# A change to a kernel

A Trainium2 kernel in raw Bass. Each change is traced through the code before it is run; then its result is given, and at the end why.

## The inputs

From the reference program:

~~~python
kernel_name = 'mk_metaformer_d2_conv_nchw128_r4_ab1854'
~~~

The reference program's inputs, by name, type and shape:

~~~text
x: float32 [2, 32, 64, 64]
L0_conv_e0b0c1: float32 [32, 32, 3, 3]
L0_conv_e0b0c2: float32 [32, 32, 3, 3]
L0_conv_e0b1c1: float32 [32, 32, 3, 3]
L0_conv_e0b1c2: float32 [32, 32, 3, 3]
L0_conv_e1b0c1: float32 [32, 32, 3, 3]
L0_conv_e1b0c2: float32 [32, 32, 3, 3]
L0_conv_e1b0ds: float32 [32, 32, 1, 1]
L0_conv_e1b1c1: float32 [32, 32, 3, 3]
L0_conv_e1b1c2: float32 [32, 32, 3, 3]
L0_conv_e2b0c1: float32 [32, 32, 3, 3]
L0_conv_e2b0c2: float32 [32, 32, 3, 3]
L0_conv_e2b0ds: float32 [32, 32, 1, 1]
L0_conv_e2b1c1: float32 [32, 32, 3, 3]
L0_conv_e2b1c2: float32 [32, 32, 3, 3]
L0_conv_dec0w: float32 [32, 32, 2, 2]
L0_conv_dec1w: float32 [32, 32, 2, 2]
L0_ffn_gate_w: float32 [16, 32]
L0_ffn_gate_b: float32 [16]
L0_ffn_weight1: float32 [16, 33, 128]
L0_ffn_weight2: float32 [16, 129, 32]
L1_conv_Wv: float32 [32, 32]
L1_conv_bv: float32 [32]
L1_conv_Wom: float32 [32, 108]
L1_conv_bom: float32 [108]
L1_conv_Wo: float32 [32, 32]
L1_conv_gamma: float32 [32]
L1_conv_beta: float32 [32]
L1_conv_Wc: float32 [32, 32]
L1_ffn_gate_w: float32 [16, 32]
L1_ffn_gate_b: float32 [16]
L1_ffn_weight1: float32 [16, 33, 128]
L1_ffn_weight2: float32 [16, 129, 32]
~~~

## The kernel

This version passes the check below. Parts that the changes do not touch are left out, as marked.

~~~python
import itertools
from contextlib import ExitStack
import numpy as np
import concourse.bass as bass
from concourse import mybir
F32 = mybir.dt.float32
I32 = mybir.dt.int32
ALU = mybir.AluOpType
ACT = mybir.ActivationFunctionType
AX_X = mybir.AxisListType.X
NI, C, HW = 2, 32, 64
R = 4
NY = HW // R
COLS = NI * NY * HW
BANK = 512
NQ = COLS // BANK
EXP, TOPK, HID = 16, 8, 128
TOK = 1024
LOW = -3.0e38
FAR = 1.0e30
G, K, CG = 4, 9, 8
SHIFT0 = -65
NSHIFT = 130
SPAN = 8
MAX_SPANS = (NSHIFT + SPAN - 1) // SPAN
MAX_PAIRS = NSHIFT // 2 + 1
MIN_TURNS = 2
TOP_SHIFT = NSHIFT - 1
SLOTS = K + 1
TAPS = K * HW
VROWS = HW + SPAN - 1
VN = VROWS * CG
PY = TOP_SHIFT + VROWS
PX = TOP_SHIFT + 6 + 1 + HW
PROW = PY * CG
PLANE = PX * PROW
NSTEPS = NSHIFT - 1
LEAD = 2
ZERO_REPEATS = 16
ZERO = NI * G * PLANE // (128 * ZERO_REPEATS)
BN_S = float(1.0 / np.sqrt(1.0 + 0.001))
S1 = ["e0b0c1", "e0b0c2", "e0b1c1", "e0b1c2", "e1b0c2", "e1b1c1", "e1b1c2", "e2b0c2", "e2b1c1", "e2b1c2"]
S2 = ["e1b0c1", "e2b0c1"]
DS = ["e1b0ds", "e2b0ds"]
DEC = ["dec0w", "dec1w"]
RAW3 = (len(S1) + len(S2)) * 288
RAWN = RAW3 + 2 * 32 + 2 * 128
def columns(*sizes):
    at, out = 0, {}
    for name, n in sizes:
        out[name] = (at, at + n)
        at += n
    return out, at
CONST, NCONST = columns(
# ... lines 55 to 58 left out
NCST = CONST["own_quarter"][0]
FIRST_CONST = CONST["row_mean"][0]
def constants():
    t = np.zeros((128, NCONST), np.float32)
    def put(name, a):
        lo, hi = CONST[name]
        t[:a.shape[0], lo:hi] = a
# ... lines 66 to 82 left out
    put("half", np.tile(np.eye(2).reshape(1, 4), (128, 1)))
# ... lines 84 to 89 left out
    put("steps", np.tile(np.concatenate([low, steps]), (128, 1)))
    put("shift", np.tile(-(SHIFT0 + np.arange(NSHIFT + 14)), (128, 1)))
    put("unit", np.stack([2 * p + 1, 2 * p, SPAN * p + SPAN - 1, SPAN * p], axis=1))
    put("bit", np.tile(2 ** np.arange(K), (128, 1)))
# ... lines 94 to 109 left out
def metaformer_kernel(nc, x, convw, gate_w, gate_b, w1, w2, w2b, wcat, wo, gamma, beta,
                      wct, consts, tap_table, bias_rows, out):
    with ExitStack() as ctx:
        def sb(name, shape, dt=F32):
            return ctx.enter_context(nc.sbuf_tensor(name, shape, dt))
        def sem(name):
            return ctx.enter_context(nc.semaphore(name))
        planes = nc.dram_tensor("planes", [NI * G * PLANE], F32, kind="Internal").ap()
        X = sb("X", [128, COLS])
# ... lines 119 to 132 left out
        arena = sb("arena", [128, 47240])
        def area(at, n):
            return arena[:, at:at + n]
        def const(name, parts=128):
            lo, hi = CONST[name]
            return cst[0:parts, lo:hi]
# ... lines 139 to 144 left out
        def skewed(at, size):
            nb, w = size // R + 1, size + 2
            n = NI * nb * w
            return tuple(area(a, n).rearrange("p (n y x) -> p n y x", n=NI, y=nb) for a in (at, at + n))
        A = [skewed(10176, 64), skewed(14664, 64), skewed(38000, 64)]
        B = [skewed(43564 + 1224 * i, 32) for i in range(3)]
        D = [skewed(26000 + 360 * i, 16) for i in range(3)]
# ... lines 152 to 154 left out
        SQ = area(21248, COLS)
        U = area(23296, COLS)
# ... lines 157 to 165 left out
        LG = area(34680, 1024)
# ... lines 167 to 171 left out
        FX = area(42888, 470)
# ... lines 173 to 177 left out
        OM = area(0, 108 * HW).rearrange("p (j y) -> p j y", y=HW)
        VAL4 = area(6912, 2048).rearrange("p (g y c) -> p g y c", g=G, c=CG)
        SMP = area(6912, 2048)
        HY = SPAN * SLOTS * HW
        hy = area(8960, 2 * HY)
        ax = area(19200, 4 * SLOTS * HW).rearrange("p (b j t) -> p b j t", b=2, j=2)
        SHT = U
        T2 = area(25344, COLS)
        VAL = area(27392, COLS)
# ... lines 187 to 206 left out
        psA = ctx.enter_context(nc.psum_tensor("psA", [128, COLS], F32))
        psW = ctx.enter_context(nc.psum_tensor("psW", [128, 2, BANK], F32))
        T0 = ctx.enter_context(nc.psum_tensor("T0", [128, BANK], F32))
        T1 = ctx.enter_context(nc.psum_tensor("T1", [128, BANK], F32))
# ... lines 211 to 235 left out
        d_seen, d_tr, d_spread, d_bc, d_rng, d_cmp = (sem("d_seen"), sem("d_tr"), sem("d_spread"), sem("d_bc"),
                                                      sem("d_rng"), sem("d_cmp"))
        d_cols, d_flat, d_words = sem("d_cols"), sem("d_flat"), sem("d_words")
        pads_zero, z_bank = sem("pads_zero"), sem("z_bank")
        hat_abs, hat_y, hy_ready, ax_ready, first_hats, first_used = (
            sem("hat_abs"), sem("hat_y"), sem("hy_ready"), sem("ax_ready"), sem("first_hats"), sem("first_used"))
        v_loaded = [sem("v_loaded0"), sem("v_loaded1")]
        p_ready, w_sum, w_zeroed, m_ready, acc_sum, pe_turn = (sem("p_ready"), sem("w_sum"), sem("w_zeroed"),
                                                               sem("m_ready"), sem("acc_sum"), sem("pe_turn"))
        act_turn, dve_turn, sp_turn = sem("act_turn"), sem("dve_turn"), sem("sp_turn")
# ... lines 246 to 250 left out
        def bank(t, q):
            return t[:, q * BANK:(q + 1) * BANK]
        def rows_of(t, q):
            return bank(t, q).rearrange("p (b x) -> p b x", x=HW)
        def block_rows(t, q):
            return t[:, :].rearrange("p (b n x) -> p n b x", n=NI, x=HW)[:, q // 2, NY // 2 * (q % 2):NY // 2 * (q % 2) + NY // 2]
        def windows(t, n, y0, ny, step=1, dx=0, w=None):
            w = w or t[0].shape[3] - 2
            x = slice(dx, dx + (w - 1) * step + 1, step)
            return (t[0][:, n, y0:y0 + (ny - 1) * step + 1:step, x],
                    t[1][:, n, y0 + 1:y0 + (ny - 1) * step + 2:step, x])
        CONVS = [("e0b0c1", A[0], A[1], None, None, 64), ("e0b0c2", A[1], A[2], A[0], None, 64),
# ... lines 263 to 267 left out
        CHUNKS, FIRST_CHUNK = [], []
# ... lines 269 to 272 left out
        def image_done(i, n):
            return FIRST_CHUNK[i] + (2 * n + 2 if CONVS[i][5] == 64 else n + 1)
        def psum_view(j):
            i, n, y0, ny = CHUNKS[j]
            size = CONVS[i][5]
            return bank(psA, j % NQ)[:, 0:ny * size].rearrange("p (y x) -> p y x", x=size)
# ... lines 279 to 285 left out
        W_ALL = 5 * 2 + 2 + 2 + 2 * R
        block = ctx.enter_context(nc.Block())
        OM_GROUPS = [(0, 3), (3, 3), (6, 3), (9, 3), (12, 3), (15, 1)]
        NOM = len(OM_GROUPS)
        OM_ACT = OM_DVE = 4 * NOM
        OWN_STEPS = 20
        def om_bank(i, r):
            return ln_bank(r) if i % 2 == 0 else bank(psA, r)
        def w_bank(b):
            return psA[:, 1024 * b:1024 * b + 1024].rearrange("p (n s y) -> p n s y", n=NI, s=SPAN)
        def acc_bank(g):
            return ln_bank(g)[:, 0:BANK]
        def offsets(axis, g):
            return OM[:, (axis * G + g) * K:(axis * G + g + 1) * K, :].rearrange("p k y -> p (k y)")
        def hold(eng, value, lo, hi, reg=None, at_least=None, at_most=None):
            reg = reg or eng.alloc_register(f"held{next(held)}")
            if at_most is None and at_least is None:
                eng.reg_mov(reg, value)
                return eng.snap(reg, min_val=lo, max_val=hi)
            raw_value = scratch_of(eng)
            eng.reg_mov(raw_value, value)
            if at_most is not None:
                eng.reg_alu(reg if at_least is None else raw_value, eng.snap(raw_value), at_most, op=ALU.min)
            if at_least is not None:
                eng.reg_alu(reg, eng.snap(raw_value), at_least, op=ALU.max)
            return eng.snap(reg, min_val=lo, max_val=hi)
        scratch = {}
        def scratch_of(eng):
            if eng not in scratch:
                scratch[eng] = eng.alloc_register(f"scratch{len(scratch)}")
            return scratch[eng]
        held = itertools.count()
        def registers(eng, *names):
            regs = {}
            for name in names:
                regs[name] = eng.alloc_register(name)
                eng.reg_mov(regs[name], 0)
            return regs
        def group_range(eng, g):
            lim = [(0, TOP_SHIFT), (0, TOP_SHIFT + 1), (0, TOP_SHIFT), (0, TOP_SHIFT + 1)]
            return [eng.value_load(ranges[0:1, 4 * g + i:4 * g + i + 1], min_val=lo, max_val=hi)
                    for i, (lo, hi) in enumerate(lim)]
        def turns(eng, xlo, xhi):
            wide = hold(eng, xhi - xlo + 4, 4 * MIN_TURNS, NSHIFT + 4, at_least=4 * MIN_TURNS)
            return hold(eng, wide >> 2, MIN_TURNS, MAX_PAIRS // 2, at_most=MAX_PAIRS // 2)
        def spans(eng, ylo, yhi):
            tall = hold(eng, yhi - ylo + SPAN, SPAN, NSHIFT + SPAN, at_least=SPAN)
            return hold(eng, tall >> 3, 1, MAX_SPANS, at_most=MAX_SPANS)
        def load(eng, reg, table, at):
            eng.reg_load(reg, table[0:1, bass.ds(at, 1)])
            return eng.snap(reg, min_val=0, max_val=(1 << 31) - 1)
        def tap_mask(eng, regs, g, ip, ic):
            x = load(eng, regs["word_a"], taps_x[:, g, :], ip)
            y = load(eng, regs["word_b"], taps_y[:, g, :], ic)
            eng.reg_alu(regs["mask"], x, y, op=ALU.bitwise_and)
            return eng.snap(regs["mask"], min_val=0, max_val=(1 << K) - 1)
        def row_steps(eng, regs, g, ip, ic):
            w = load(eng, regs["word_a"], rows_y[:, g, :], ip)
            first = hold(eng, (w & 255) - ic * SPAN, 0, SPAN - 1, reg=regs["row"], at_least=0, at_most=SPAN - 1)
            last = hold(eng, (w >> 8) - ic * SPAN, 1, SPAN, reg=regs["last"], at_most=SPAN, at_least=first + 1)
            twice = hold(eng, last - first + 1, 2, SPAN + 1, reg=regs["last"], at_least=2)
            count = hold(eng, twice >> 1, 1, SPAN // 2, reg=regs["rows"], at_least=1)
            first = hold(eng, first, 0, SPAN - 2, reg=regs["row"], at_most=SPAN - count * 2, at_least=0)
            return first, count
        def following(eng, regs, g, ic, nc, own, after):
            more = hold(eng, ic + 1 < nc, 0, 1, reg=regs["more"]) if g < G - 1 else None
            if g == G - 1:
                return g, own[0], hold(eng, own[1] + ic * SPAN + SPAN, 0, TOP_SHIFT, reg=regs["next_y"], at_most=TOP_SHIFT), ic + 1
            return (hold(eng, more * -1 + (g + 1), g, g + 1, reg=regs["next_g"]),
                    hold(eng, more * (own[0] - after[0]) + after[0], 0, TOP_SHIFT, reg=regs["next_x"]),
                    hold(eng, more * (own[1] + ic * SPAN + SPAN - after[1]) + after[1], 0, TOP_SHIFT, reg=regs["next_y"],
                         at_most=TOP_SHIFT), None)
        def load_ffn(sp, f):
            for i in range(4):
                sp.dma_start(W1g[32 * i:32 * i + 32], w1[f, i:EXP:4, 0:C, :].rearrange("a d h -> d a h"))\
                    .then_inc(ffn_in, 16)
            sp.dma_start(own, consts[:, NCST:]).then_inc(ffn_in, 16)
            for n in range(NI):
                sp.dma_start(W1b[16 * n:16 * n + 16], w1[f, :, C, :]).then_inc(ffn_in, 16)
            sp.dma_start(W2s, w2[f, :, 0:HID].rearrange("e h o -> h e o")).then_inc(ffn_in, 16)
            sp.dma_start(W2b, w2b[f]).then_inc(ffn_in, 16)
            sp.dma_start(gb, bass.AP(gate_b.tensor, f * EXP, [[0, 8], [1, EXP], [1, 1]])).then_inc(ffn_in, 16)
            for r in range(R):
                sp.dma_start(graw[32 * r:32 * r + 32, :], gate_w[f]).then_inc(ffn_in, 16)
        FFN_IN = 16 * (5 + NI + 3 + R)
        def dcn_sync(sp, l, regs):
# ... lines 372 to 375 left out
            else:
                for b in range(2):
                    sp.wait_ge(v_loaded[b], hold(sp, sp.snap(regs["units"]) * 16, 0, 1 << 20))
                    sp.sem_inc(sp_turn, 1)
            for n in range(NI):
# ... lines 381 to 383 left out
            sp.wait_ge(d_vst, 32 * (l + 1))
            sp.wait_ge(d_rng, l + 1)
            def load_rows(b, g, x, y):
                for j in range(2):
                    src = bass.AP(planes.tensor, g * PLANE + x * PROW + y * CG + j * PROW,
                                  [[PROW, HW], [G * PLANE, NI], [1, VN]])
                    sp.dma_start(Vt[64 * j:64 * j + 64, b], src).then_inc(v_loaded[b], 16)
            def weighed(g, ip, ic):
                _, count = row_steps(sp, regs, g, ip, ic)
                sp.reg_add(regs["steps"], regs["steps"], count * 2)
                sp.reg_add(regs["units"], regs["units"], 1)
                sp.wait_ge(m_ready, sp.snap(regs["steps"]))
# ... lines 396 to 416 left out
        def _(sp):
# ... lines 418 to 431 left out
            sp.dma_start(tap_lut[:, :], tap_table).then_inc(small_in, 16)
            sp.dma_start(vecs[:, 0:1], bass.AP(gamma.tensor, 0, [[0, R], [1, C], [1, 1]])).then_inc(small_in, 16)
            sp.dma_start(vecs[:, 1:2], bass.AP(beta.tensor, 0, [[0, R], [1, C], [1, 1]])).then_inc(small_in, 16)
            load_ffn(sp, 0)
            regs = registers(sp, "steps", "units", "word_a", "row", "last", "rows", "more", "next_g", "next_x", "next_y", "x")
# ... lines 437 to 449 left out
        def _(pool):
            for r in range(R):
                pool.dma_start(raw[32 * r:32 * r + 32, :], convw).then_inc(raw_in, 16)
            pool.memset(Tw, 0.0).then_inc(w_zero, 1)
            pool.memset(area(7616, 896), 0.0).then_inc(w_zero, 1)
            pool.memset(Dw, 0.0).then_inc(w_zero, 1)
            pool.wait_ge(w_zero, 3)
            pool.wait_ge(raw_in, 16 * R)
            made = [0]
            def scaled_copy(dst, src, by):
                if made[0]:
                    pool.wait_ge(w_ready, made[0])
                pool.tensor_scalar(dst, src, by, None, ALU.mult).then_inc(w_ready, 1)
                made[0] += 1
            for ri, at in ((0, 0), (1, 1), (2, 2), (3, -1)):
                for ro in range(2):
                    e = 1 - at + 2 * ro
                    if 0 <= e <= 2:
                        for v in range(2):
                            scaled_copy(S3[32 * ri:32 * ri + 32, 0, v, :, 32 * ro:32 * ro + 32],
                                        raw3[32 * ri:32 * ri + 32, len(S1) + v, :, e, :], BN_S)
            for v in range(2):
                scaled_copy(S3[96:128, 1, v, :, 32:64], raw3[96:128, len(S1) + v, :, 0, :], BN_S)
            for ro in range(2):
                rows = slice(64 * ro, 64 * ro + 32)
                scaled_copy(E3[rows, :, 32 * ro:32 * ro + 32], raw_ds[rows, :, :], BN_S)
            for ri in range(R):
                for v in range(2):
                    scaled_copy(D3[32 * ri:32 * ri + 32, v, ri // 2, :, (ri % 2) * 64:(ri % 2) * 64 + 64],
                                raw_up[32 * ri:32 * ri + 32, v], BN_S * BN_S)
            assert made[0] == W_ALL, made[0]
            pool.wait_ge(w_ready, made[0])
            pool.memset(zeros, 0.0).then_inc(zeroed, 1)
            pool.wait_ge(zeroed, 1)
            pool.dma_start(planes.rearrange("(p a w) -> p a w", p=128, a=ZERO_REPEATS),
                           zeros.rearrange("p (a w) -> p a w", a=1).broadcast_to([128, ZERO_REPEATS, ZERO]))\
                .then_inc(planes_zero, 16)
            regs = registers(pool, "halves", "spans", "next_g", "next_x", "next_y", "more")
            for l in range(2):
                pool.wait_ge(d_rng, l + 1)
                group = [group_range(pool, g) for g in range(G)]
                for g in range(G):
                    xlo, xhi, ylo, yhi = group[g]
                    after = (group[g + 1][0], group[g + 1][2]) if g < G - 1 else None
                    nc_ = spans(pool, ylo, yhi)
                    with pool.Fori(0, nc_) as ic:
                        pool.reg_add(regs["spans"], regs["spans"], 1)
                        to = hold(pool, (pool.snap(regs["spans"]) & 1) * HY, 0, HY)
                        ng, _, _, _ = following(pool, regs, g, ic, nc_, (xlo, ylo), after)
                        for half in range(2):
                            pool.reg_add(regs["halves"], regs["halves"], 1)
                            pool.wait_ge(hat_y, pool.snap(regs["halves"]))
                            h = hy[:, bass.ds(to + half * (HY // 2), HY // 2)].rearrange(
                                "p (s t) -> p s t", s=SPAN // 2)[:, :, 0:TAPS]
                            w = OM[:, :, :].rearrange("p j y -> p (j y)")[:, bass.ds((ng + 2 * G) * TAPS, TAPS)]
                            pool.tensor_tensor(h, h, w.rearrange("p (s t) -> p s t", s=1).broadcast_to(
                                [128, SPAN // 2, TAPS]), ALU.mult).then_inc(hy_ready, 1)
            pool.wait_ge(planes_zero, 16)
        BANDS = [[(0, 0, 2, 1), (1, 0, 2, 0), (2, 1, 2, 0), (3, 0, 1, 2)],
                 [(0, 1, 2, 0), (1, 0, 1, 2), (2, 0, 2, 1), (3, 0, 2, 0)]]
        def band(h, ri, lo, hi, e):
            rows = slice(32 * ri, 32 * ri + 32)
            return (T3[rows, h, :, :, 32 * lo:32 * hi].rearrange("p v k m -> p (v k) m"),
                    raw3[rows, 0:len(S1), :, e:e + hi - lo, :].rearrange("p v k e o -> p (v k) (e o)"))
        def banded_act(act):
            act.wait_ge(w_zero, 1)
            act.wait_ge(raw_in, 16 * R)
            for one in BANDS[0]:
                dst, src = band(0, *one)
                act.activation(dst, src, ACT.Copy, scale=BN_S).then_inc(t_ready, 1)
        def banded_dve(dve):
            dve.wait_ge(w_zero, 1)
            dve.wait_ge(raw_in, 16 * R)
            for one in BANDS[1]:
                dst, src = band(1, *one)
                dve.tensor_scalar(dst, src, BN_S, None, ALU.mult).then_inc(t_ready, 1)
        def ln_bank(q):
            return [psW[:, 0], psW[:, 1], T0, T1][q]
# ... lines 528 to 544 left out
        def ln_act(act, i, eps):
            for q in range(NQ):
                act.wait_ge(ln_cent, NQ * i + q + 1)
                act.activation(bank(SQ, q), bank(XCt, q), ACT.Square).then_inc(ln_sq, 1)
            for q in range(NQ):
                act.wait_ge(ln_var, NQ * i + q + 1)
                act.activation(ln_sd[:, 16 * q:16 * q + 16], ln_bank(q)[:, 0:16], ACT.Sqrt, bias=const(eps))\
                    .then_inc(ln_std, 1)
        def ln_dve(dve, i, src, ready, dst, after=None):
            for q in range(NQ):
                ready(dve, q)
# ... lines 556 to 564 left out
            for q in range(NQ):
                dve.wait_ge(ln_wide, NQ * i + q + 1)
                dve.tensor_tensor(dst(q), rows_of(XCt, q), rows_of(psA, q), ALU.mult).then_inc(ln_out, 1)
                if after is not None:
                    after(q)
        def x_loaded(eng, q):
            if q % 2 == 0:
                eng.wait_ge(x_in[q // 2], 16 * R)
        def x_updated(stage):
            return lambda eng, q: eng.wait_ge(x_upd, NQ * stage + q + 1)
# ... lines 575 to 577 left out
            def pair(ps, weights, moving, **flags):
                for h in range(2):
                    mm = pe.matmul(ps[64 * h:64 * h + 64], weights[h], moving[h], skip_group_check=True,
                                   tile_position=(0, 64 * h), **flags)
                return mm
# ... lines 583 to 634 left out
        def up_bank(q):
            return [bank(psA, 2), bank(psA, 3), psW[:, 0], psW[:, 1]][q]
        TOP, LAST = slice(0, 96), slice(96, 128)
        BOTTOM = ((slice(0, 32), 0), (slice(32, 64), 1), (slice(64, 96), 1), (slice(96, 128), 1))
# ... lines 639 to 653 left out
        def x0_below(dve):
            def after(q):
                n = q // 2
                if q % 2 == 0:
                    return
                for qq in (q - 1, q):
                    y0 = 8 * (qq % 2)
                    u = bank(U, qq).rearrange("p (y x) -> p y x", x=HW)
                    dve.wait_ge(ln_out, qq + 1)
                    for rows, dy in BOTTOM[1:]:
                        dve.tensor_copy(A[0][1][rows, n, y0 + dy:y0 + 8 + dy, 1:65], u[rows]).then_inc(x0_bot, 1)
            return after
        def unet_dve(dve):
            for j, (i, n, y0, ny) in enumerate(CHUNKS):
# ... lines 668 to 683 left out
                if 6 <= i <= 7:
# ... lines 685 to 687 left out
                    for rows, dy in ((TOP, 0), (LAST, 1)):
                        dve.scalar_tensor_tensor(out=dst[rows], in0=A[0][0][rows, m, y + dy:y + dy + 8, 1:65], scalar=BN_S,
                                                 in1=dst[rows], op0=ALU.mult, op1=ALU.add).then_inc(f0_added, 1)
            dve.wait_ge(f1_scaled, 4)
            for n in range(NI):
# ... lines 693 to 717 left out
        OB = FX[:, 396:460].rearrange("p (h o) -> p h o", h=2)
# ... lines 719 to 722 left out
        def ffn_pe(pe, f):
            pe.wait_ge(f_gw, f + 1)
            for pr in range(NQ):
                pe.wait_ge(ln_out, NQ * (1 if f == 0 else 3) + pr + 1)
                for h in range(2):
                    for r in range(R):
# ... lines 729 to 802 left out
        def ffn_dve(dve, f):
# ... lines 804 to 806 left out
            dve.tensor_tensor(Gh.rearrange("p h (a e) -> p h a e", a=2),
                              graw.rearrange("p (h a e) -> p h a e", h=1, a=1).broadcast_to([128, 2, 2, EXP]),
                              const("half").rearrange("p (h a e) -> p h a e", h=2, e=1).broadcast_to(
                                  [128, 2, 2, EXP]), ALU.mult).then_inc(f_gw, 1)
            dve.memset(Ee[:, TOK:TOK + 8], 0.0).then_inc(f_one, 1)
            dve.wait_ge(f_lg, f + 1)
# ... lines 813 to 817 left out
            dve.tensor_tensor(spread.rearrange("p (q j) -> p q j", q=4),
                              top8.rearrange("p (q j) -> p q j", q=1).broadcast_to([128, 4, 8]),
                              const("quarter").rearrange("p (q j) -> p q j", j=1).broadcast_to([128, 4, 8]),
                              ALU.mult).then_inc(f_ex, 1)
            dve.wait_ge(f_cand, f + 1)
            dve.tensor_copy(cand, cand_ps).then_inc(f_ct, 1)
# ... lines 824 to 830 left out
            dve.wait_ge(f_back, f + 1)
            dve.tensor_scalar(nmax, back_ps[:, 32:33], -1.0, None, ALU.mult).then_inc(f_max, 1)
            dve.tensor_tensor(picked.rearrange("p (q j) -> p q j", q=4),
                              back_ps[:, 0:32].rearrange("p (q j) -> p q j", q=4),
                              const("quarter").rearrange("p (q j) -> p q j", j=1).broadcast_to([128, 4, 8]),
                              ALU.mult).then_inc(f_msk, 1)
            dve.wait_ge(f_msk, 3 * f + 1)
            dve.tensor_reduce(keep, picked.rearrange("p (q j) -> p j q", q=4), AX_X, ALU.add).then_inc(f_msk, 1)
            dve.wait_ge(f_msk, 3 * f + 2)
            dve.tensor_scalar(drop, keep, -1.0, -LOW, ALU.add, ALU.mult).then_inc(f_msk, 1)
            dve.tensor_tensor(chosen, keep, top8, ALU.mult).then_inc(f_chosen, 1)
            dve.wait_ge(f_msk, 3 * f + 3)
            dve.wait_ge(f_chosen, 2 * f + 1)
# ... lines 844 to 856 left out
            dve.tensor_tensor(own_pool, T1[:, 0:256].rearrange("p (j c) -> p j c", j=8),
                              own[:, 0:8].rearrange("p (j c) -> p j c", c=1).broadcast_to([128, 8, C]),
                              ALU.mult).then_inc(f_own, 1)
            dve.wait_ge(f_own, f + 1)
            dve.tensor_reduce(own_sum, own_pool.rearrange("p j c -> p c j"), AX_X, ALU.add).then_inc(f_sum, 1)
            dve.wait_ge(f_sum, f + 1)
            dve.wait_ge(f_rden, f + 1)
            dve.tensor_scalar(own_rep, own_sum.rearrange("p (a c) -> p a c", a=1).broadcast_to([128, 4, C]), rden, None,
                              ALU.mult).then_inc(f_rep, 1)
            dve.wait_ge(f_spread, f + 1)
            dve.tensor_tensor(pool_bd,
                              T0[:, 0:32].rearrange("p (a n e) -> p a n e", a=1, n=NI).broadcast_to([128, 4, NI, EXP]),
                              own[:, 8:72].rearrange("p (a n e) -> p a n e", a=4, n=1).broadcast_to(
                                  [128, 4, NI, EXP]), ALU.mult).then_inc(f_bd, 1)
            dve.wait_ge(f_h, f + 1)
            dve.tensor_tensor(hid_in, T1[0:32, 0:HID], W1b, ALU.add).then_inc(f_hb, 1)
# ... lines 873 to 884 left out
        def om_out(i, r):
            y0, ny = OM_GROUPS[i]
            rows = slice(R * y0 + r, R * (y0 + ny - 1) + r + 1, R)
            ps = om_bank(i, r)[:, 0:140 * ny].rearrange("p (t j) -> p t j", t=ny)
            return ((OM[:, :, rows], ps[:, :, 0:108].rearrange("p t j -> p j t")),
                    (VAL4[:, :, rows, :], ps[:, :, 108:140].rearrange("p t (g c) -> p g t c", g=G)))
        def dcn_pe(pe, l, regs):
# ... lines 892 to 918 left out
            def clear(bank_):
                return pe.matmul(bank_, ident, zero_bank, start=True, stop=True, skip_group_check=True)
# ... lines 921 to 962 left out
            def accumulate(g, ip, ic):
                _, count = row_steps(pe, regs, g, ip, ic)
                with pe.Fori(0, count):
                    for i in range(2):
                        pe.wait_ge(m_ready, pe.snap(regs["steps"]) + (i + 1))
                        for n in range(NI):
                            mm = pe.matmul(acc_bank(g)[64 * n:64 * n + 64], const("stack"),
                                           Mt[:, i, BANK * n:BANK * (n + 1)], start=False, stop=True,
                                           skip_group_check=True, tile_position=(0, 64 * n))
                        mm.then_inc(acc_sum, 1)
                    pe.reg_add(regs["steps"], regs["steps"], 2)
            for g in range(G):
                xlo, xhi, ylo, yhi = group_range(pe, g)
                m, nc_ = turns(pe, xlo, xhi), spans(pe, ylo, yhi)
                with pe.Fori(0, nc_) as ic:
                    sums(g, 0, ic, 0)
                    with pe.Fori(1, m) as i:
                        sums(g, i * 2 - 1, ic, 1)
                        accumulate(g, i * 2 - 2, ic)
# ... lines 982 to 989 left out
                if b % 4 == 3:
                    mm.then_inc(d_turn, 1)
            pe.wait_ge(d_val, NQ * (l + 1))
            for q in range(NQ):
                pe.matmul(bank(psA, q), Wo_bd[:, :], bank(VAL, q), start=True, stop=True).then_inc(d_wo, 1)
            pe.wait_ge(d_agg, l + 1)
            pe.matmul(T0[:, 0:1], const("row_mean"), small[:, 8:9], start=True, stop=True).then_inc(d_mean, 1)
            pe.wait_ge(d_dev, 3 * l + 3)
            pe.matmul(T1[:, 0:1], const("row_mean"), small[:, 10:11], start=True, stop=True).then_inc(d_varm, 1)
            if l == 1:
                for q in range(NQ):
                    pe.wait_ge(d_zs, q + 1)
                    pe.matmul(bank(psA, q), Wc_bd[:, :], bank(Zt, q), start=True, stop=True).then_inc(d_wc, 1)
        def val_out(k):
            return (VAL.rearrange("p (n b x) -> p b n x", n=NI, b=NY)[:, 4 * k:4 * k + 4],
                    bank(psA, k).rearrange("p (b n x) -> p b n x", b=4, n=NI))
        def smp_out(g):
            return (SMP.rearrange("p (y g c) -> p g y c", g=G, c=CG)[:, g],
                    acc_bank(g).rearrange("p (y c) -> p y c", c=CG))
        def dcn_act(act, l, regs):
            if l > 0:
                act.wait_ge(hy_ready, hold(act, act.snap(regs["spans"]) * 2 + 1, 1, 1 << 10))
            for i in range(NOM):
                act.wait_ge(d_om, NOM * l + i + 1)
                for r in (0, 1):
                    for dst, src in om_out(i, r):
                        act.activation(dst, src, ACT.Copy).then_inc(d_act, 1)
            planes_of = OM.rearrange("p j y -> p (j y)")
            act.wait_ge(d_rng, l + 1)
            act.wait_ge(z_bank, 1)
            def hats(dst, src, at, done):
                n = dst.shape[1]
                for i in range(n):
                    act.activation(dst[:, i], src, ACT.Abs, bias=const("shift")[:, bass.ds(at + i, 1)]).then_inc(hat_abs, 1)
                act.reg_add(regs["abses"], regs["abses"], n)
                act.wait_ge(hat_abs, act.snap(regs["abses"]))
                if done is not ax_ready:
                    act.sem_inc(act_turn, 1)
                act.activation(dst, dst, ACT.Relu, bias=1.0, scale=-1.0).then_inc(done, 1)
            def pair_hats(b, g, x):
                hats(ax[:, b, :, 0:TAPS], planes_of[:, bass.ds(g * TAPS, TAPS)], x, ax_ready)
            def row_hats(to, g, y, s0, n, done):
                dst = hy[:, bass.ds(to + s0 * (SLOTS * HW), n * SLOTS * HW)].rearrange("p (s t) -> p s t", s=n)
                hats(dst[:, :, 0:TAPS], planes_of[:, bass.ds(g * TAPS + G * TAPS, TAPS)], y + s0, done)
            def clear_weights(b, g, ip, ic):
                _, count = row_steps(act, regs, g, ip, ic)
                act.reg_add(regs["steps"], regs["steps"], count * 2)
                act.wait_ge(m_ready, act.snap(regs["steps"]))
                act.activation(psA[:, 1024 * b:1024 * b + 1024].rearrange("p (n t) -> p n t", n=NI),
                               zero_bank.rearrange("p (n t) -> p n t", n=1).broadcast_to([128, NI, BANK]), ACT.Copy)\
                    .then_inc(w_zeroed, 1)
            group = [group_range(act, g) for g in range(G)]
            to = hold(act, (act.snap(regs["spans"]) & 1) * HY, 0, HY)
            pair_hats(0, 0, group[0][0])
            for k in range(4):
                row_hats(to, 0, group[0][2], 2 * k, 2, first_hats)
            pair_hats(1, 0, group[0][0] + 2)
            act.wait_ge(d_words, l + 1)
            for g in range(G):
                xlo, xhi, ylo, yhi = group[g]
                after = (group[g + 1][0], group[g + 1][2]) if g < G - 1 else None
                m, nc_ = turns(act, xlo, xhi), spans(act, ylo, yhi)
                with act.Fori(0, nc_) as ic:
# ... lines 1053 to 1055 left out
                    row_hats(to, ng, ny, 0, SPAN // 2, hat_y)
                    act.wait_ge(first_used, act.snap(regs["spans"]))
                    with act.Fori(1, m) as i:
                        for b in range(2):
# ... lines 1060 to 1063 left out
                    for b in range(2):
                        pair_hats(b, ng, nx + 2 * b)
                        clear_weights(b, g, m * 2 + (b - 2), ic)
            act.wait_ge(acc_sum, act.snap(regs["steps"]) + LEAD)
# ... lines 1068 to 1078 left out
            for q in range(NQ):
                if l == 0:
                    act.activation(block_rows(T2, q), rows_of(psA, q), ACT.Relu, bias=small[:, 14:15],
                                   scale=small[:, 13:14]).then_inc(d_bn, 1)
                else:
                    act.activation(bank(Zt, q), bank(psA, q), ACT.Identity, bias=small[:, 14:15],
                                   scale=small[:, 13:14]).then_inc(d_bn, 1)
        def dcn_dve(dve, l, regs):
            if l == 0:
                dve.wait_ge(small_in, 16 * (4 * R + 3))
                rs = const("rowsel")
                for w, i in ((Wo_bd, 0), (Wc_bd, 1)):
                    dve.tensor_tensor(w[:, :].rearrange("p (r c) -> p r c", r=R),
                                      wraw[:, i, :].rearrange("p (r c) -> p r c", r=1).broadcast_to([128, R, C]),
                                      rs.rearrange("p (r c) -> p r c", c=1).broadcast_to([128, R, C]),
                                      ALU.mult).then_inc(bd_ready, 1)
                hy_pad = hy.rearrange("p (s k y) -> p s k y", k=SLOTS, y=HW)[:, :, K, :]
                ax_pad = ax.rearrange("p b j (k y) -> p (b j) k y", k=SLOTS)[:, :, K, :]
                dve.wait_ge(ln_out, 3 * NQ)
                dve.memset(hy_pad, 0.0).then_inc(pads_zero, 1)
                dve.memset(ax_pad, 0.0).then_inc(pads_zero, 1)
                dve.memset(zero_bank, 0.0).then_inc(z_bank, 1)
                dve.sem_inc(hy_ready, 1)
            else:
                dve.wait_ge(hy_ready, dve.snap(regs["spans"]) * 2 + 1)
                dve.sem_inc(dve_turn, 1)
                dve.wait_ge(ax_ready, dve.snap(regs["hats"]))
                dve.sem_inc(dve_turn, 1)
                for b in range(2):
                    dve.wait_ge(v_loaded[b], dve.snap(regs["loads"]) * 16)
                    dve.sem_inc(dve_turn, 1)
            for i in range(NOM):
                dve.wait_ge(d_om, NOM * l + i + 1)
                for r in (2, 3):
                    for dst, src in om_out(i, r):
                        dve.tensor_copy(dst, src).then_inc(d_dve, 1)
            own = [0]
            def step(ins):
                ins.then_inc(d_cmp, 1)
                own[0] += 1
            def settle():
                dve.wait_ge(d_cmp, OWN_STEPS * l + own[0])
            dve.wait_ge(d_act, OM_ACT * (l + 1))
            dve.wait_ge(d_dve, OM_DVE * (l + 1))
            for h, op in enumerate((ALU.min, ALU.max)):
                dve.tensor_reduce(seen[:, 72 * h:72 * h + 72], OM[:, 0:72, :], AX_X, op).then_inc(d_seen, 1)
            dve.wait_ge(d_tr, l + 1)
            for h, op in enumerate((ALU.min, ALU.max)):
                step(dve.tensor_reduce(extreme[0:72, h:h + 1], ln_bank(0)[0:72, 128 * h:128 * h + 128], AX_X, op))
            settle()
            for h in range(2):
                step(dve.tensor_scalar(step_cmp[:, h], const("steps", 72)[:, NSTEPS * h:NSTEPS * (h + 1)],
                                       extreme[0:72, h:h + 1], None, ALU.is_le))
            settle()
            step(dve.tensor_reduce(tally[0:72], step_cmp, AX_X, ALU.add))
            settle()
            for h in range(2):
                dve.tensor_scalar(spread_in[:, h], ident[0:72, 0:72], tally[0:72, h:h + 1], None, ALU.mult)\
                    .then_inc(d_spread, 1)
            dve.wait_ge(d_bc, l + 1)
            step(dve.tensor_copy(box, ln_bank(1)[:, 0:144].rearrange("p (h a k) -> p h a k", h=2, k=K)))
            settle()
            step(dve.tensor_reduce(base, box[:, 0], AX_X, ALU.min))
            step(dve.tensor_reduce(top, box[:, 1], AX_X, ALU.max))
            settle()
            ends_of = ranges[:, :].rearrange("p (g a h) -> p h a g", g=G, a=2)
            for h, v in enumerate((base, top)):
                ins = dve.tensor_copy(ends_of[:, h], v[0:1].rearrange("p (a g) -> p a g", a=2))
            ins.then_inc(d_rng, 1)
            step(dve.tensor_tensor(rel, box, base.rearrange("p (h a k) -> p h a k", h=1, k=1).broadcast_to([128, 2, 8, K]),
                                   ALU.subtract))
# ... lines 1150 to 1179 left out
            dve.wait_ge(d_words, l + 1)
            masks = OM.rearrange("p j y -> p (j y)")[:, 2 * G * TAPS:2 * G * TAPS + TAPS]
            to = hold(dve, (dve.snap(regs["spans"]) & 1) * HY, 0, HY)
            for k in range(4):
                h = hy[:, bass.ds(to + k * (HY // 4), HY // 4)].rearrange("p (s t) -> p s t", s=2)[:, :, 0:TAPS]
                dve.wait_ge(first_hats, 4 * l + k + 1)
                ins = dve.tensor_tensor(h, h, masks.rearrange("p (s t) -> p s t", s=1).broadcast_to([128, 2, TAPS]), ALU.mult)
            step(ins)
            settle()
            assert own[0] == OWN_STEPS, own[0]
            if l == 0:
                dve.wait_ge(pads_zero, 2)
            def weights(g, ip, ic, b, rows_at):
                mask = tap_mask(dve, regs, g, ip, ic)
                load(dve, regs["list"], tap_lut, mask * 2)
                load(dve, regs["pairs"], tap_lut, mask * 2 + 1)
                dve.reg_mov(regs["gate"], dve.snap(regs["ended"]) + LEAD)
                dve.reg_mov(regs["ended"], dve.snap(regs["taps"]))
                dve.reg_add(regs["hats"], regs["hats"], 1)
                dve.wait_ge(ax_ready, dve.snap(regs["hats"]))
                dve.sem_inc(dve_turn, 1)
                with dve.Fori(0, dve.snap(regs["pairs"], min_val=1, max_val=5)):
                    w = dve.snap(regs["list"])
                    slots = (hold(dve, (w & 15) * HW, 0, K * HW, reg=regs["slot0"]),
                             hold(dve, (w >> 4 & 15) * -HW + K * HW, 0, K * HW, reg=regs["slot1"]))
                    for i in range(2):
                        along_y = hy[:, bass.ds(rows_at, HY)].rearrange("p (j s t) -> p j s t", j=1, s=SPAN)[
                            :, :, :, bass.ds(slots[i], HW)]
                        along_x = ax[:, b].rearrange("p j (s t) -> p j s t", s=1)[:, :, :, bass.ds(slots[i], HW)]
                        dve.wait_ge(w_sum, dve.snap(regs["gate"]) + i)
                        dve.tensor_tensor(Pt[:, b, i].rearrange("p (j s y) -> p j s y", j=2, s=SPAN),
                                          along_y.broadcast_to([128, 2, SPAN, HW]), along_x.broadcast_to([128, 2, SPAN, HW]),
                                          ALU.mult).then_inc(p_ready, 1)
                    dve.reg_mov(regs["list"], w >> 8)
                    dve.reg_add(regs["taps"], regs["taps"], 2)
                    dve.reg_mov(regs["gate"], dve.snap(regs["taps"]) + (LEAD - 1))
            def weigh(g, ip, ic, b, summed):
                first, count = row_steps(dve, regs, g, ip, ic)
                dve.wait_ge(w_sum, dve.snap(summed) + LEAD)
                dve.wait_ge(v_loaded[b], dve.snap(regs["loads"]) * 16 + (32 - 16 * b))
                dve.reg_add(regs["loads"], regs["loads"], 1)
                with dve.Fori(0, count) as t:
                    for i in range(2):
                        s = hold(dve, first + t * 2 + i, 0, SPAN - 1, reg=regs["step"])
                        w = psA[:, 1024 * b:1024 * b + 1024].rearrange("p (n t) -> p n t", n=NI)[:, :, bass.ds(s * HW, HW)]
                        dve.wait_ge(acc_sum, dve.snap(regs["steps"]) + (LEAD - 1 + i))
                        dve.tensor_tensor(Mt[:, i].rearrange("p (n y c) -> p n y c", n=NI, c=CG),
                                          Vt[:, b, :, bass.ds(s * CG, HW * CG)].rearrange("p n (y c) -> p n y c", c=CG),
                                          w.rearrange("p n (y c) -> p n y c", c=1).broadcast_to([128, NI, HW, CG]),
                                          ALU.mult).then_inc(m_ready, 1)
                    dve.reg_add(regs["steps"], regs["steps"], 2)
            for g in range(G):
                xlo, xhi, ylo, yhi = group_range(dve, g)
                m, nc_ = turns(dve, xlo, xhi), spans(dve, ylo, yhi)
                with dve.Fori(0, nc_) as ic:
                    done = dve.snap(regs["spans"])
                    rows_at = hold(dve, (done & 1) * HY, 0, HY)
                    dve.wait_ge(hy_ready, done * 2 + 1)
                    dve.sem_inc(dve_turn, 1)
                    weights(g, 0, ic, 0, rows_at)
                    dve.memset(first_mark, 0.0).then_inc(first_used, 1)
                    with dve.Fori(1, m) as i:
                        weights(g, i * 2 - 1, ic, 1, rows_at)
                        weigh(g, i * 2 - 2, ic, 0, regs["ended"])
                        weights(g, i * 2, ic, 0, rows_at)
                        weigh(g, i * 2 - 1, ic, 1, regs["ended"])
                    weights(g, m * 2 - 1, ic, 1, rows_at)
                    weigh(g, m * 2 - 2, ic, 0, regs["ended"])
                    weigh(g, m * 2 - 1, ic, 1, regs["taps"])
                    dve.reg_add(regs["spans"], regs["spans"], 1)
            dve.reg_add(regs["hats"], regs["hats"], 2)
            dve.reg_add(regs["loads"], regs["loads"], 2)
            dve.wait_ge(acc_sum, dve.snap(regs["steps"]) + LEAD)
            for g in range(0, G, 2):
                dst, src = smp_out(g)
                dve.tensor_copy(dst, src).then_inc(d_smp, 1)
            for k in range(0, NQ, 2):
                dve.wait_ge(d_turn, NQ * l + k + 1)
                dst, src = val_out(k)
                dve.tensor_copy(dst, src).then_inc(d_val, 1)
            for q in range(NQ):
                dve.wait_ge(d_wo, NQ * l + q + 1)
                dve.bn_stats(stats[:, q, :], bank(psA, q)).then_inc(d_st, 1)
            dve.wait_ge(d_st, NQ * (l + 1))
            dve.bn_aggr(small[:, 8:10], stats[:, :, :]).then_inc(d_agg, 1)
            dve.wait_ge(d_mean, l + 1)
            dve.tensor_tensor(small[:, 12:13], small[:, 8:9], T0[:, 0:1], ALU.subtract).then_inc(d_dev, 1)
            dve.wait_ge(d_dev, 3 * l + 1)
            dve.tensor_tensor(small[:, 12:13], small[:, 12:13], small[:, 12:13], ALU.mult).then_inc(d_dev, 1)
            dve.wait_ge(d_dev, 3 * l + 2)
            dve.wait_ge(d_agg, l + 1)
# ... lines 1271 to 1273 left out
            dve.wait_ge(d_sc, 4 * l + 1)
            dve.tensor_tensor(small[:, 13:14], small[:, 13:14], vecs[:, 0:1], ALU.mult).then_inc(d_sc, 1)
            dve.wait_ge(d_sc, 4 * l + 2)
            dve.tensor_tensor(small[:, 15:16], T0[:, 0:1], small[:, 13:14], ALU.mult).then_inc(d_sc, 1)
            dve.wait_ge(d_sc, 4 * l + 3)
            dve.tensor_tensor(small[:, 14:15], vecs[:, 1:2], small[:, 15:16], ALU.subtract).then_inc(d_sc, 1)
# ... lines 1280 to 1286 left out
        LN_FOR = [(0, x_loaded, "eps6"), (1, x_updated(0), "eps5"), (2, x_updated(1), "eps6"),
                  (3, x_updated(2), "eps5")]
        @block.tensor
        def _(pe):
            pe.wait_ge(ln_cst_in, 16)
            regs = registers(pe, "taps", "steps", "units", "word_a", "word_b", "mask", "pairs", "row", "last", "rows")
            ln_pe(pe, 0, X, x_loaded)
            unet_pe(pe)
# ... lines 1295 to 1301 left out
            ffn_pe(pe, 1)
        @block.scalar
        def _(act):
            act.wait_ge(ln_cst_in, 16)
            regs = registers(act, "abses", "steps", "spans", "word_a", "row", "last", "rows", "more", "next_g", "next_x", "next_y", "x")
            banded_act(act)
            ln_act(act, 0, "eps6")
            unet_act(act)
            act.wait_ge(cst_in, 16)
            ln_act(act, 1, "eps5")
            ffn_act(act, 0)
            ln_act(act, 2, "eps6")
            for l in range(2):
                dcn_act(act, l, regs)
            ln_act(act, 3, "eps5")
            ffn_act(act, 1)
        @block.vector
        def _(dve):
            dve.memset(biases[:, :, :], 0.0).then_inc(biases_zero, 1)
            dve.wait_ge(ln_cst_in, 16)
            regs = registers(dve, "taps", "ended", "gate", "steps", "hats", "spans", "loads", "word_a", "word_b", "mask", "list",
                             "pairs", "row", "last", "rows", "slot0", "slot1", "step")
            for top, bot in A + B + D:
                nb, w = top.shape[2], top.shape[3]
                dve.memset(top[:, :, 0:nb, 0:w:w - 1], 0.0).then_inc(borders, 1)
                dve.memset(bot[:, :, 0:nb, 0:w:w - 1], 0.0).then_inc(borders, 1)
                dve.memset(top[96:128, :, 0, 1:w - 1], 0.0).then_inc(borders, 1)
                dve.memset(bot[0:32, :, nb - 1, 1:w - 1], 0.0).then_inc(borders, 1)
            banded_dve(dve)
            ln_dve(dve, 0, X, x_loaded, lambda q: rows_of(U, q), after=x0_below(dve))
            unet_dve(dve)
            dve.wait_ge(cst_in, 16)
            ln_dve(dve, 1, X, x_updated(0), lambda q: rows_of(U, q))
            ffn_dve(dve, 0)
            ln_dve(dve, 2, X, x_updated(1), lambda q: block_rows(U, q))
            for l in range(2):
                dcn_dve(dve, l, regs)
            ln_dve(dve, 3, X, x_updated(2), lambda q: rows_of(U, q))
            ffn_dve(dve, 1)
def prepare(inputs):
    def a(name):
        return np.asarray(inputs[name])
    w3 = np.stack([a("L0_conv_" + n) for n in S1 + S2])
    w3 = w3.transpose(2, 0, 4, 3, 1)[:, :, :, ::-1, :].reshape(C, RAW3)
    ds = np.stack([a("L0_conv_" + n)[:, :, 0, 0] for n in DS]).transpose(2, 0, 1).reshape(C, 64)
    dec = np.stack([a("L0_conv_" + n) for n in DEC]).transpose(1, 0, 4, 3, 2).reshape(C, 256)
    wom = a("L1_conv_Wom").reshape(C, G, 27)
    bom = a("L1_conv_bom").reshape(1, G, 27)
    def planes(t):
        n = t.shape[0]
        off = t[:, :, 0:18].reshape(n, G, 3, 3, 2).transpose(0, 4, 1, 3, 2)
        mask = t[:, :, 18:27].reshape(n, 1, G, 3, 3).transpose(0, 1, 2, 4, 3)
        return np.concatenate([off, mask], axis=1).reshape(n, 108)
    kx, ky = np.divmod(np.arange(K), 3)
    tap = np.concatenate([np.tile(kx - 1, G), np.tile(ky - 1, G), np.zeros(K * G + C)]).astype(np.float32)
    bias = np.concatenate([planes(bom)[0], a("L1_conv_bv")])
    arrays = {
        "x": a("x"),
        "convw": np.concatenate([w3, ds, dec], axis=1),
        "gate_w": np.stack([a(f"L{f}_ffn_gate_w").T for f in range(2)]),
        "gate_b": np.stack([a(f"L{f}_ffn_gate_b") for f in range(2)]),
# ... lines 1363 to 1372 left out
        "bias_rows": np.stack([np.tile(bias, 3), np.tile(tap, 3)]),
    }
    return {k: np.ascontiguousarray(v) for k, v in arrays.items()}
def kernel(**inputs):
    import concourse.bacc as _bacc
    from concourse.bass_utils import run_bass_kernel_spmd as _run
    nc = _bacc.Bacc("TRN2", target_bir_lowering=False, num_devices=1)
    arrays, args = {}, []
    for name, a in prepare(inputs).items():
        arrays[f"in_{name}"] = a
        args.append(nc.dram_tensor(f"in_{name}", a.shape, mybir.dt.from_np(a.dtype), kind="ExternalInput").ap())
    out = nc.dram_tensor("out_x", (NI, C, HW, HW), F32, kind="ExternalOutput").ap()
    metaformer_kernel(nc, *args, out)
    return _run(nc, [arrays], core_ids=[0]).results[0]["out_x"]
~~~

## The check

Each version is built for the chip and then run in the instruction-level simulator with its race detector on. The run must end, and the outputs must be finite and agree with the reference within bounds. A version can fail by a data race, a semaphore race, a deadlock, NaN or inf, wrong values, a read of memory that it has not written, or a refusal by the build. The simulator fills memory that was never written with NaN and refuses most reads of bytes that still belong to an earlier tile.

## Change 1, to the kernel above

~~~diff
--- before.py
+++ after.py
@@ -484,26 +484,6 @@
             pool.dma_start(planes.rearrange("(p a w) -> p a w", p=128, a=ZERO_REPEATS),
                            zeros.rearrange("p (a w) -> p a w", a=1).broadcast_to([128, ZERO_REPEATS, ZERO]))\
                 .then_inc(planes_zero, 16)
-            regs = registers(pool, "halves", "spans", "next_g", "next_x", "next_y", "more")
-            for l in range(2):
-                pool.wait_ge(d_rng, l + 1)
-                group = [group_range(pool, g) for g in range(G)]
-                for g in range(G):
-                    xlo, xhi, ylo, yhi = group[g]
-                    after = (group[g + 1][0], group[g + 1][2]) if g < G - 1 else None
-                    nc_ = spans(pool, ylo, yhi)
-                    with pool.Fori(0, nc_) as ic:
-                        pool.reg_add(regs["spans"], regs["spans"], 1)
-                        to = hold(pool, (pool.snap(regs["spans"]) & 1) * HY, 0, HY)
-                        ng, _, _, _ = following(pool, regs, g, ic, nc_, (xlo, ylo), after)
-                        for half in range(2):
-                            pool.reg_add(regs["halves"], regs["halves"], 1)
-                            pool.wait_ge(hat_y, pool.snap(regs["halves"]))
-                            h = hy[:, bass.ds(to + half * (HY // 2), HY // 2)].rearrange(
-                                "p (s t) -> p s t", s=SPAN // 2)[:, :, 0:TAPS]
-                            w = OM[:, :, :].rearrange("p j y -> p (j y)")[:, bass.ds((ng + 2 * G) * TAPS, TAPS)]
-                            pool.tensor_tensor(h, h, w.rearrange("p (s t) -> p s t", s=1).broadcast_to(
-                                [128, SPAN // 2, TAPS]), ALU.mult).then_inc(hy_ready, 1)
             pool.wait_ge(planes_zero, 16)
         BANDS = [[(0, 0, 2, 1), (1, 0, 2, 0), (2, 1, 2, 0), (3, 0, 1, 2)],
                  [(0, 1, 2, 0), (1, 0, 1, 2), (2, 0, 2, 1), (3, 0, 2, 0)]]
@@ -1213,6 +1193,15 @@
                     dve.reg_mov(regs["list"], w >> 8)
                     dve.reg_add(regs["taps"], regs["taps"], 2)
                     dve.reg_mov(regs["gate"], dve.snap(regs["taps"]) + (LEAD - 1))
+            def mask_next(g, ic, to, more):
+                ng = hold(dve, more * -1 + (g + 1), g, g + 1, reg=regs["next_g"]) if g < G - 1 else g
+                for half in range(2):
+                    h = hy[:, bass.ds(to + half * (HY // 2), HY // 2)].rearrange(
+                        "p (s t) -> p s t", s=SPAN // 2)[:, :, 0:TAPS]
+                    w = OM[:, :, :].rearrange("p j y -> p (j y)")[:, bass.ds((ng + 2 * G) * TAPS, TAPS)]
+                    dve.wait_ge(hat_y, dve.snap(regs["spans"]) * 2 + (1 + half))
+                    dve.tensor_tensor(h, h, w.rearrange("p (s t) -> p s t", s=1).broadcast_to(
+                        [128, SPAN // 2, TAPS]), ALU.mult).then_inc(hy_ready, 1)
             def weigh(g, ip, ic, b, summed):
                 first, count = row_steps(dve, regs, g, ip, ic)
                 dve.wait_ge(w_sum, dve.snap(summed) + LEAD)
@@ -1245,6 +1234,9 @@
                         weigh(g, i * 2 - 1, ic, 1, regs["ended"])
                     weights(g, m * 2 - 1, ic, 1, rows_at)
                     weigh(g, m * 2 - 2, ic, 0, regs["ended"])
+                    next_at = hold(dve, ((done + 1) & 1) * HY, 0, HY)
+                    more = hold(dve, ic + 1 < nc_, 0, 1, reg=regs["more"]) if g < G - 1 else None
+                    mask_next(g, ic, next_at, more)
                     weigh(g, m * 2 - 1, ic, 1, regs["taps"])
                     dve.reg_add(regs["spans"], regs["spans"], 1)
             dve.reg_add(regs["hats"], regs["hats"], 2)
@@ -1320,7 +1312,7 @@
             dve.memset(biases[:, :, :], 0.0).then_inc(biases_zero, 1)
             dve.wait_ge(ln_cst_in, 16)
             regs = registers(dve, "taps", "ended", "gate", "steps", "hats", "spans", "loads", "word_a", "word_b", "mask", "list",
-                             "pairs", "row", "last", "rows", "slot0", "slot1", "step")
+                             "pairs", "row", "last", "rows", "slot0", "slot1", "step", "more", "next_g")
             for top, bot in A + B + D:
                 nb, w = top.shape[2], top.shape[3]
                 dve.memset(top[:, :, 0:nb, 0:w:w - 1], 0.0).then_inc(borders, 1)
~~~

### Trace

**1. The hunks in order.**
- Hunk 1 removes Pool's registers and its loop over l, g, ic. With it go the waits on `d_rng` and `hat_y`, the in-place mask product on `hy`, and two `hy_ready` increments per span.
- Hunk 2 adds `mask_next` to `dcn_dve`. It touches `hy`, `OM`, `hat_y`, `hy_ready` and register `next_g`.
- Hunk 3 calls it in each span, between `weigh(g, m * 2 - 2, ic, 0, ...)` and `weigh(g, m * 2 - 1, ic, 1, ...)`, with `next_at` and `more`.
- Hunk 4 adds the names `more` and `next_g` to the Vector engine's registers.

Parts of `dcn_act`, `dcn_pe`, `dcn_sync` and `sums` are left out, including lines 1053-1055 and 1060-1063 inside the scalar span loop.

**2. Semaphore counts for `hat_y`.** Pool added one to `halves` and then waited, so span k (from 0) waited for 2k+1 and 2k+2. The new line is `dve.wait_ge(hat_y, dve.snap(regs["spans"]) * 2 + (1 + half))`. `regs["spans"]` rises only at the end of the span, so in span k it holds k. Span 0 waits 1, 2; span 5 waits 11, 12. If layer 0 has T spans, the first span of layer 1 waits 2T+1, 2T+2, since the registers are made once outside the l loop. The values are the old ones.

**3. Semaphore counts for `hy_ready`.** It starts at 1 through `dve.sem_inc(hy_ready, 1)` for l == 0. Each span adds 2. After span k it is 2k+3. Span k+1 waits `done * 2 + 1` = 2k+3, so both halves must have completed. This wait is still needed on one engine: the Trainium skill, on VectorE, says the DRAIN does not make a same-engine read-after-write safe. The wait supplies the order. At l == 1 both scalar and vector wait for 2T+1, which is reached once the last span of layer 0 has masked.

**4. Buffer parity.** Pool incremented first and used `spans & 1`, giving (k+1)&1. The new value is `((done + 1) & 1) * HY`, also (k+1)&1. Span 0 masks offset 5120 while `rows_at` is 0; span 1 masks 0 while 5120 is read. The halves are 4 steps × 640 = 2560 elements, and the scalar `row_hats(to, ng, ny, 0, SPAN // 2, hat_y)` writes to + 0 for 4 steps, so half 0 matches its producer. The second half's call is unseen, but Pool's loop consumed the same layout and count.

**5. Mask index.** `following` on Pool gave `more * -1 + (g + 1)` for g < 3 and g for g = 3. `mask_next` repeats that. With g = 0 and another span left, more = 1 and ng = 0; on the last span ng = 1. The largest start is (3 + 8)·576 = 6336, ending at 6912, exactly the end of `OM`. For g = 3 the start is a Python integer, a form that `row_hats(to, 0, ...)` already gives to `bass.ds`. `more` is None there but is not read.

**6. Does waiting on `hat_y` inside the Vector queue close a cycle?** This is the main new risk: Pool could wait beside the Vector engine, but now the last `weigh` sits behind the wait. The scalar engine must deliver half 0 and half 1 of span k without needing `weigh(2m-1)` of span k.
- Half 0 is issued before `act.wait_ge(first_used, ...)`, so it needs nothing from this span's weighing.
- Half 1 must lie in lines 1060-1063, because the printed text from 1064 on (the closing `for b in range(2)` loop and then `acc_sum`) holds no other `hat_y` call. That places it before the closing `clear_weights(b, g, m * 2 + (b - 2), ic)`, the first printed place that needs `weigh(2m-1)`.
- The printed closing calls use m·2-2 and m·2-1. The hidden loop body therefore plausibly clears up to 2m-3, whose `weigh` has been issued in the last trip of the vector's `Fori(1, m)`.

For m = 2: the vector runs weights 0, 1, weigh 0, weights 2, weigh 1, weights 3, weigh 2, then the mask. Scalar clearing for 0 and 1 needs weigh 0 and 1, both ahead of the mask. No printed line makes half 1 depend on weigh 3. A hidden wait in 1060-1063 cannot be ruled out from sight, but none is indicated.

**7. The rest of the chain before the mask.** `weigh(2m-2)` waits for `w_sum`, `v_loaded[0]` and `acc_sum`. None of these printed waits depends on `hy_ready` of the coming span. The sums of pair 2m-1 may still be running; the mask does not touch `Pt`, `Mt` or PSUM. The last `weigh` uses `regs["taps"]`, `loads` and `steps`, which `mask_next` leaves alone.

**8. Races on `hy`.**
- *Scalar write, then vector mask:* ordered by `hat_y`, attached to the Relu.
- *Vector reads of a buffer in span k-1, then scalar overwrite in span k:* the scalar ends span k-1 in `clear_weights(1, g, 2m-1)`, which waits for `m_ready` of the last `weigh`, issued behind all of that span's `weights`. VectorE is a strict FIFO.
- *Vector mask, then scalar overwrite two spans later:* behind several such waits, and the mask now precedes the last `m_ready`, which is stronger than with Pool.
- *Layer change:* the scalar's first write to `OM` or `hy` in layer 1 follows its `hy_ready` wait for 2T+1. The vector's own `OM` writes follow the same wait.

**9. After layer 1.** Pool's final mask used to run on its own. Now `m_ready` from the final `weigh` and `acc_sum` come after it in the queue, so later reuse of the arena is no looser. Pool's removed `d_rng` wait guarded only Pool's own reads of `ranges`, which are gone too. `planes_zero` is still waited for on Pool.

**10. Could a semaphore race appear?** `hat_y` has one producer, the scalar queue, and one printed consumer. `hy_ready` now has one producing engine; its increments come after that engine's earlier waits in program order. The scalar's layer-1 wait precedes its `d_act` increments, for which the vector waits before it can mask again. Different increments cannot meet the same wait out of turn.

**11. Legality and registers.** Both inputs start at partition 0, so the quadrant hang rule does not apply. The broadcast product on `hy` in place is the shape already used by the `first_hats` masking on this engine. Register growth is two names plus one held value per group and layer. `more` and `next_g` are both declared before use. The Trainium skill does not give a register limit; the growth is small beside some eighteen names.

**12. Weighing.** Counts, parity, mask index and bounds all agree with the removed code. The riskiest new access is the in-place write to `hy[next_at]` behind a blocking `hat_y` wait. It closes with `done * 2 + 1` for the reader and with the scalar's order, which puts both halves ahead of the closing `clear_weights`. The remaining doubt is the unseen lines 1060-1063, where a hidden dependence would be a hang. The forecast is a pass, probably slower.

Verdict before the run: it passes the check (chance of passing: 89 in 100).

### Result

The version passed the check. It also gave the right result on a Trainium2 chip.

## Why change 1 passed

A near version failed with a data race:

~~~text
RaceCondition: Single-core race (core 0)
READ(arena) without proper synchronization with prior op WRITE(arena) which is DVE instruction #404, but this READ is only synchronized with DVE instructions through #403.
Prior Instruction I-18783 : DVE TensorTensor out=[dt.float32@arena_set:R[DVE_tmp_18788][[47240, 128], [640, 4], [1, 576]]] in=[dt.float32@arena_set:R[DVE_tmp_18788][[47240, 128], [640, 4], [1, 576]], dt.float32@arena_set:R[DVE_tmp_18796][[47240, 128], [0, 4], [1, 576]]] op=AluOpType.mult  update:S[hy_ready]++1
[cut]
~~~

From that version to this one:

~~~diff
--- before.py
+++ after.py
@@ -989,5 +989,5 @@
         def dcn_act(act, l, regs):
             if l > 0:
-                act.wait_ge(hy_ready, hold(act, act.snap(regs["spans"]) * 2, 0, 1 << 10))
+                act.wait_ge(hy_ready, hold(act, act.snap(regs["spans"]) * 2 + 1, 1, 1 << 10))
             for i in range(NOM):
                 act.wait_ge(d_om, NOM * l + i + 1)
@@ -1079,5 +1079,8 @@
                 dve.memset(ax_pad, 0.0).then_inc(pads_zero, 1)
                 dve.memset(zero_bank, 0.0).then_inc(z_bank, 1)
+                dve.sem_inc(hy_ready, 1)
             else:
+                dve.wait_ge(hy_ready, dve.snap(regs["spans"]) * 2 + 1)
+                dve.sem_inc(dve_turn, 1)
                 dve.wait_ge(ax_ready, dve.snap(regs["hats"]))
                 dve.sem_inc(dve_turn, 1)
@@ -1221,4 +1224,6 @@
                     done = dve.snap(regs["spans"])
                     rows_at = hold(dve, (done & 1) * HY, 0, HY)
+                    dve.wait_ge(hy_ready, done * 2 + 1)
+                    dve.sem_inc(dve_turn, 1)
                     weights(g, 0, ic, 0, rows_at)
                     dve.memset(first_mark, 0.0).then_inc(first_used, 1)
~~~

The fragile point is a read after a write on one engine. `mask_next` writes `hy` in place at `next_at`, and in the next span `weights` reads that buffer as `along_y`. Both now run on the Vector engine. The Trainium skill's VectorE page says that the DRAIN does not make a same-engine read-after-write safe.

`dve.wait_ge(hy_ready, done * 2 + 1)` keeps it right. The semaphore starts at 1 through `dve.sem_inc(hy_ready, 1)` and gains 2 per span, so span 0 starts at 1, span 1 needs 3 and span 2 needs 5. The values from 3 on are reached only when both halves of the preceding mask have completed; the 1 for span 0 comes from the initial increment.

The near version lacks that wait and the initial increment. Its message names as prior write a DVE TensorTensor over `[640, 4], [1, 576]` with `update:S[hy_ready]++1`, which is the shape and semaphore of `mask_next`. The READ is synchronized only through #403, not #404. The message is cut before the reader; likely it is the next span's `along_y`.

The act wait there, `act.snap(regs["spans"]) * 2`, matched a count from 0, so its `+ 1` follows the new offset.

No deadlock arose from the new `hat_y` waits on the Vector queue. The chip run gave the right result as well.

The trace in hindsight. The forecast was right. Step 3 decided it: it took the `hy_ready` wait as necessary between instructions of one engine, and the near version's race bears that out. The counts recheck: 2k+3 after span k, offsets 0 and 5120, halves of 2560, mask end 6912, eighteen old register names.

Step 6 rested on left-out lines: that half 1 "must lie in lines 1060-1063" is an inference, since another omitted stretch stands in the same loop. The pass settles its open doubt about a hang for the checked inputs, and step 11's doubt about the register limit. "Probably slower" in step 12 is not run.

To carry over. When an in-place product moves onto the engine that later reads it, check that a semaphore wait on its completion still stands before the first read, and that its count includes any initial increment.
